# A change to a kernel

A Trainium2 kernel in raw Bass. Each change is traced through the code before it is run; then its result is given, and at the end why.

## The inputs

From the reference program:

~~~python
kernel_name = 'mk_conv_preact_d4_conv_nchw16_e4bbe3'
~~~

The reference program's inputs, by name, type and shape:

~~~text
x: float32 [16, 16, 256, 256]
L0_conv_weight: float32 [16, 16, 3, 3]
L1_conv_W1: float32 [4, 1, 3, 3]
L1_conv_b1: float32 [4]
L1_conv_Wred: float32 [1, 4, 1, 1]
L1_conv_bred: float32 [1]
L1_conv_Wspan: float32 [9, 1, 1, 1]
L1_conv_bspan: float32 [9]
L1_conv_W2: float32 [16, 64, 3, 3]
L1_conv_b2: float32 [16]
L1_conv_Weca: float32 [3]
L2_conv_w: float32 [16]
L2_conv_b: float32 [1]
~~~

## The kernel

This version passes the check below. Parts that the changes do not touch are left out, as marked.

~~~python
from contextlib import ExitStack
import concourse.bass as bass
from concourse import mybir
IMAGES, CHANNELS, SIDE = 16, 16, 256
FEATURES = 4
BLOCK = 8
BLOCKS = SIDE // BLOCK
HALF = BLOCKS // 2
PAD = SIDE + 2
PIXELS = SIDE * SIDE
PAIRS = BLOCKS // 2
P = 128
GROUPS = 4
ROW_N = CHANNELS * PAD
EULER = 2.718281828459045
XSLOTS = 2
WINDOW = 6
WINDOWS = 21
RING = 16
UNITS = 16
TAPS = 6
def window_pairs(s):
    if s == 0:
        return [(slot, slot) for slot in range(4)]
    if s == WINDOWS - 1:
        return [(slot, 3 * s + 1 + slot) for slot in range(4)]
    return [(slot, 3 * s + slot) for slot in range(1, 4)]
def last_window(u):
    return min((4 * u + 4) // 3, WINDOWS - 1)
def pass_table():
    table, done, steps = {}, 0, WINDOWS + 1
    ready = [TAPS * sum(last_window(u) + 3 <= s for u in range(UNITS)) for s in range(steps)]
    total, first = ready[-1], next(s for s in range(steps) if ready[s])
    for s in range(steps):
        for part in range(2):
            goal = (total * (2 * (s - first) + part + 1) + 2 * (steps - first) - 1) // (2 * (steps - first))
            upto = max(done, min(ready[s], goal))
            table[s, part] = [(k // TAPS, k % TAPS) for k in range(done, upto)]
# ... lines 39 to 41 left out
PASSES, REST = pass_table()
def build(nc, x, consts, n_scr, out):
    f32 = mybir.dt.float32
    ALU = mybir.AluOpType
    ACT = mybir.ActivationFunctionType
    AX = mybir.AxisListType
    ctx = ExitStack()
    with ctx:
        def sb(name, shape):
            return ctx.enter_context(nc.sbuf_tensor(name, shape, f32))
        def sem(name):
            return ctx.enter_context(nc.semaphore(name))
        xt = sb("xt", [P, XSLOTS * BLOCKS, PAD])
        rt = sb("rt", [P, 3, 2, GROUPS * PAD])
        hs = sb("hs", [P, 2 * BLOCK * PAD])
        near_t = sb("near_t", [P, RING, PAD])
        near_b = sb("near_b", [P, RING + 2, PAD])
        ft = sb("ft", [P, 2, GROUPS, PAD])
        fb = sb("fb", [P, 2, GROUPS, SIDE])
        ti = sb("ti", [P, 2, GROUPS, SIDE])
        qt = sb("qt", [P, 2, GROUPS, SIDE])
# ... lines 63 to 65 left out
        yt = ti[:, :, :, :].rearrange("p a g w -> p (a g w)").rearrange("p (k w) -> p k w", w=512)
        junk = [hs[:, SIDE * k:SIDE * (k + 1)] for k in range(16)]
        junk += [t[:, a, g, :] for t in (qt, fb) for a in range(2) for g in range(GROUPS)]
        ct = sb("ct", [P, 2, 512])
        w0 = sb("w0", [P, 4, P])
        w0s = sb("w0s", [P, 4, P])
        w1 = sb("w1", [P, 3, 32])
        wq = sb("wq", [P, 32])
        wab = sb("wab", [P, 2, 2, 3, 32])
        w2 = sb("w2", [P, 2, TAPS, 32])
# ... lines 76 to 79 left out
        bcol = sb("bcol", [P, 6])
# ... lines 81 to 83 left out
        mvh, gsh, tvh = sb("mvh", [P, 2]), sb("gsh", [P, 4]), sb("tvh", [P, 4])
# ... lines 85 to 112 left out
        psum = ctx.enter_context(nc.psum_tensor("psum", [P, 8, 512], f32))
# ... lines 114 to 116 left out
        x_wrapped = sem("x_wrapped")
# ... lines 118 to 126 left out
        r_loaded = [sem(f"r_{k}_loaded") for k in range(3)]
        f_summed, ft_made, fb_made = sem("f_summed"), sem("ft_made"), sem("fb_made")
        q_summed, q_made = sem("q_summed"), sem("q_made")
        ab_summed, ab_mult, ti_made = sem("ab_summed"), sem("ab_mult"), sem("ti_made")
        nt_loaded = [sem("near_t_even_loaded"), sem("near_t_odd_loaded")]
        nb_loaded = [sem("near_b_even_loaded"), sem("near_b_odd_loaded")]
        c_summed, c_used = sem("c_summed"), sem("c_used")
# ... lines 134 to 140 left out
        swap_summed, coef3_ready, out_stored = sem("swap_summed"), sem("coef3_ready"), sem("out_stored")
        out_made = [sem("out_top_made"), sem("out_bottom_made")]
        MADE = 6
        HALO_DMAS, OUT_DMAS, R_DMAS = 9, 8, 8
        def need(eng, on, value):
            if value > 0:
                eng.wait_ge(on, value)
        def landed(bottom, w):
            dmas = 0
            for v in range(w % 2, w + 1, 2):
                dmas += len(window_pairs(v % WINDOWS)) + (bottom and v % WINDOWS == 0)
            return 16 * dmas
        LANDED = [[landed(bottom, w) for w in range(IMAGES * WINDOWS)] for bottom in (False, True)]
        def blocks(img, b, n):
            at = (img % XSLOTS) * BLOCKS + b
            return xt[:, at:at + n, 1:SIDE + 1]
# ... lines 157 to 165 left out
        def _(sp):
# ... lines 167 to 172 left out
            def load_x(n, k):
                need(sp, x_loaded[k % 2], (n * (PAIRS // 2) + k // 2) * 32)
                for b in (2 * k, 2 * k + 1):
                    src = x[n:n + 1, :, b * BLOCK:(b + 1) * BLOCK, :]
                    sp.dma_start(xt[:, (n % XSLOTS) * BLOCKS + b, 1:SIDE + 1],
                                 bass.AP(src.tensor, src.offset, [[SIDE, BLOCK], [PIXELS, CHANNELS], [1, SIDE]])
                                 ).then_inc(x_loaded[k % 2], 16)
            def load_halo(n, half):
                b0 = (n % XSLOTS) * BLOCKS + half * HALF
                wrap = (n % XSLOTS) * BLOCKS + (1 - half) * (BLOCKS - 1)
                for dx in range(3):
                    up, down = 32 * dx, 32 * dx + 16
                    last, first, cols = xt[112:128, :, :], xt[0:16, :, :], slice(dx, dx + SIDE)
                    if half == 0:
                        parts = [(up, 1, last, b0, HALF - 1), (up, 0, last, wrap, 1), (down, 0, first, b0 + 1, HALF)]
                    else:
                        parts = [(up, 0, last, b0 - 1, HALF), (down, 0, first, b0 + 1, HALF - 1), (down, HALF - 1, first, wrap, 1)]
                    for at, b, rows, src, n_blocks in parts:
                        sp.dma_start(halo[half][at:at + 16, b:b + n_blocks, :],
                                     rows[:, src:src + n_blocks, cols]).then_inc(halo_loaded[half], 16)
            def near_top(i, s):
                w = i * WINDOWS + s
                sp.wait_ge(ti_made, w + 1)
                for slot, pair in window_pairs(s):
                    need(sp, c_summed, i * UNITS + ((pair - RING) // 4 + 1 if pair >= RING else 0))
                    sp.dma_start(near_t[:, pair % RING, 1:SIDE + 1], ti[slot::4, w % 2, :, :]).then_inc(nt_loaded[w % 2], 16)
            def phase_a(i, n):
                for s in range(WINDOWS + 1):
                    if s > 0:
                        near_top(i, s - 1)
                    if n is not None:
                        if s == 1:
                            need(sp, out_stored, i * OUT_DMAS * 16)
                        if 1 <= s <= PAIRS:
                            load_x(n, s - 1)
                        if s == PAIRS + 2:
                            sp.wait_ge(x_wrapped, (n + 1) * 2)
                            load_halo(n, 0)
                if n is not None:
                    sp.wait_ge(f_summed, (i + 1) * WINDOWS * 2)
                    load_halo(n, 1)
            def phase_b(t, n):
                if n is not None:
                    for k in range(4):
                        sp.wait_ge(n_made, n * 6 + (2, 4, 5, 6)[k])
                        sp.dma_start(n_scr[8 * BLOCK * k + 1:8 * BLOCK * (k + 1) + 1, :]
                                     .rearrange("(b r) (c w) -> (r c) b w", r=BLOCK, c=CHANNELS),
                                     n_stage[:, k % 2, 0:8, :]).then_inc(n_stored[k % 2], 16)
                if t is not None:
                    for half in range(2):
                        sp.wait_ge(out_made[half], (t + 1) * HALF)
                    for r in range(BLOCK):
                        at = (t % XSLOTS) * BLOCKS
                        sp.dma_start(out[t:t + 1, :, r:SIDE:BLOCK, :].rearrange("a c b w -> (a c) b w"),
                                     xt[16 * r:16 * r + 16, at:at + BLOCKS, 1:SIDE + 1]).then_inc(out_stored, 16)
# ... lines 228 to 238 left out
        def _(pool):
# ... lines 240 to 245 left out
            def rstd(img, k, src):
                pool.wait_ge(var_ready[k], img + 1)
                nc.gpsimd.tensor_tensor(rs[k][:, :], src[:, 2:4], expo[:, :], ALU.pow).then_inc(rstd_ready[k], 1)
            def load_r(i, s):
                w = i * WINDOWS + s
                need(pool, f_summed, 2 * (w - 2))
                for half in range(2):
                    for g in range(GROUPS):
                        src = n_scr[half * (SIDE // 2) + WINDOW * s:half * (SIDE // 2) + WINDOW * s + 10, g * GROUPS * PAD:]
                        pool.dma_start(rt[32 * g:32 * g + 30, w % 3, half, 0:GROUPS * PAD - 2],
                                       bass.AP(src.tensor, src.offset, [[ROW_N, 10], [1, 3], [1, GROUPS * PAD - 2]])
                                       ).then_inc(r_loaded[w % 3], 16)
            def near_bottom(i, s):
                w = i * WINDOWS + s
                pool.wait_ge(fb_made, 2 * w + 2)
                for slot, pair in window_pairs(s):
                    need(pool, c_summed, i * UNITS + ((pair - RING) // 4 + 1 if pair >= RING else 0))
                    kept = {0: [RING], 1: [1, RING + 1]}.get(pair, [pair % RING])
                    for at in kept:
                        pool.dma_start(near_b[:, at, 1:SIDE + 1], fb[slot::4, w % 2, :, :]).then_inc(nb_loaded[w % 2], 16)
            def phase_a(i, n):
                for half in range(2):
                    pool.wait_ge(n_stored[half], (i + 1) * 32)
                load_r(i, 0)
                load_r(i, 1)
                for s in range(WINDOWS + 1):
                    if s + 2 < WINDOWS:
                        load_r(i, s + 2)
                    if s > 0:
                        near_bottom(i, s - 1)
                    if n is not None and s == WINDOWS - 1:
                        rstd(n, 0, tvh)
            def phase_b(t, n):
                if t is not None:
                    pool.wait_ge(glog_ready, t + 1)
                    nc.gpsimd.tensor_tensor(gexp[:, :], euler[:, :], glog[:, :], ALU.pow).then_inc(gexp_ready, 1)
                    rstd(t, 2, tvt)
                if n is not None:
                    rstd(n, 1, tvh)
                if t is not None:
                    nc.gpsimd.memset(acc[:, :], 0.0).then_inc(acc_added, 1)
                    for k in range(PAIRS):
                        pool.wait_ge(acc_added, t * (PAIRS + 1) + k + 1)
                        pool.wait_ge(y_added, t * PAIRS + k + 1)
                        nc.gpsimd.tensor_tensor(acc[:, :].rearrange("p (b w) -> p b w", w=SIDE), acc[:, :].rearrange("p (b w) -> p b w", w=SIDE),
                                                blocks(t, 2 * k, 2), ALU.add).then_inc(acc_added, 1)
                    rstd(t, 3, tvt)
# ... lines 293 to 295 left out
        def _(pe):
            pe.wait_ge(consts_in, 144)
            pe.wait_ge(const_made, MADE)
            def group_stats(img, k, small, mv, mats):
                pe.wait_ge(stat_ready[k], img + 1)
                for m, mat in enumerate(mats):
                    last = nc.tensor.matmul(small[:, 2 * m:2 * m + 2], avg[:, mat, :], mv[:, :], start=True, stop=True)
                last.then_inc(group_ready[k], 1)
            def conv1(i, s, turn):
                w = i * WINDOWS + s
                if turn == 0:
                    pe.wait_ge(r_loaded[w % 3], (w // 3 + 1) * R_DMAS * 16)
                need(pe, ft_made, 2 * w + turn)
                need(pe, fb_made, 2 * w + turn)
                for half in range(2):
                    kind = 0 if half == 0 else 1 if s < WINDOWS - 1 else 2
                    for g in range(GROUPS):
                        for a in range(2):
                            row = 32 * (2 * turn + a)
                            last = nc.tensor.matmul(psum[32 * g:32 * g + 32, a, SIDE * half:SIDE * (half + 1)], w1[row:row + 30, kind, :],
                                                    rt[row:row + 30, w % 3, half, g * PAD:g * PAD + SIDE], start=True, stop=True)
                last.then_inc(f_summed, 1)
            def reduce(i, s):
                w = i * WINDOWS + s
                pe.wait_ge(fb_made, 2 * w + 2)
                need(pe, ti_made, w)
                for c in range(GROUPS):
                    for g in range(GROUPS):
                        last = nc.tensor.matmul(psum[32 * c:32 * c + 32, 4 + g, 0:SIDE], wq[32 * g:32 * g + 32, :],
                                                fb[32 * g:32 * g + 32, w % 2, c, :], start=True, stop=True)
                last.then_inc(q_summed, 1)
            def spans(i, s):
                w = i * WINDOWS + s
                pe.wait_ge(ft_made, 2 * w + 2)
                pe.wait_ge(q_made, w + 1)
                for k in range(2):
                    for dx in range(3):
                        for c in range(GROUPS):
                            for g in range(GROUPS):
                                last = nc.tensor.matmul(psum[32 * c:32 * c + 32, 4 + g, SIDE * k:SIDE * (k + 1)],
                                                        wab[32 * g:32 * g + 32, int(s == WINDOWS - 1), k, dx, :],
                                                        ft[32 * g:32 * g + 32, w % 2, c, dx:dx + SIDE], start=(dx == 0), stop=(dx == 2))
                last.then_inc(ab_summed, 1)
            def conv2(i, u, k):
                bank = psum[:, 2 + u % 2, :]
                if k == 0:
                    w = i * WINDOWS + last_window(u)
                    for v in (w - 1, w):
                        need(pe, nt_loaded[v % 2], LANDED[0][v])
                        need(pe, nb_loaded[v % 2], LANDED[1][v])
                    need(pe, c_used, i * UNITS + u - 1)
                for s in range(4):
                    ring, kind, v = ((near_t, 0, 2 * u + s) if s < 2 else (near_b, 1, 2 * u + s - 2))
                    tap = (k + 3 * kind) % TAPS
                    e, dx = tap // 3, tap % 3
                    rows = 32 * s
                    at = (2 * v + e + kind) % RING
                    if kind == 1 and v == 31:
                        step = 17 if e else 1
                        last = nc.tensor.matmul(bank[rows:rows + 32, :], w2[:, kind, tap, :], ring[:, at:at + step + 1:step, dx:dx + SIDE],
                                                start=(k == 0), stop=(k == TAPS - 1))
                    elif at + 1 < RING:
                        last = nc.tensor.matmul(bank[rows:rows + 32, :], w2[:, kind, tap, :], ring[:, at:at + 2, dx:dx + SIDE],
                                                start=(k == 0), stop=(k == TAPS - 1))
                    else:
                        for j, slot in enumerate((at, 0)):
                            last = nc.tensor.matmul(bank[rows:rows + 32, SIDE * j:SIDE * (j + 1)], w2[:, kind, tap, :],
                                                    ring[:, slot, dx:dx + SIDE], start=False, stop=(k == TAPS - 1 and j == 1))
                if u == UNITS - 1 and k == TAPS - 2:
                    for d in range(3):
                        nc.tensor.matmul(bank[32:64, SIDE:2 * SIDE], w2[:, 1, 3 + d, :], near_b[:, RING, d:d + SIDE], start=False, stop=False)
                        nc.tensor.matmul(bank[96:128, SIDE:2 * SIDE], w2[:, 0, d, :], near_t[:, 0, d:d + SIDE], start=False, stop=False)
                if k == TAPS - 1:
                    last.then_inc(c_summed, 1)
# ... lines 370 to 372 left out
            def head_bias(n):
                if n is not None:
                    pe.wait_ge(w0_ready, (n + 1) * 4)
                    for k in range(3):
                        nc.tensor.matmul(small_h[:, 8:9], w0s[:, k, :], gsh[:, 0:1], start=(k == 0), stop=False)
                    nc.tensor.matmul(small_h[:, 8:9], w0s[0:96, 3, :], gsh[0:96, 2:3], start=False, stop=True).then_inc(bias0_ready, 1)
            def tail_logit(t):
                pe.wait_ge(ti_made, (t + 1) * WINDOWS)
                pe.wait_ge(pool_ready, t + 1)
                nc.tensor.matmul(small_t[:, 0:1], avg[:, 4, :], pooled[:, 0:1], start=True, stop=True).then_inc(logit_ready, 1)
            def tail_bias(t):
                pe.wait_ge(wl_ready, (t + 1) * 2)
                nc.tensor.matmul(small_t[:, 4:5], wl[:, :], ab[:, 1:2], start=True, stop=True).then_inc(bias2_ready, 1)
            def phase_a(i, n):
                if i > 0:
                    pe.wait_ge(vs_made, i)
                    pe.wait_ge(y_used, i * PAIRS)
                for s in range(WINDOWS + 1):
                    if s < WINDOWS:
                        conv1(i, s, 0)
                    if s > 0:
                        spans(i, s - 1)
                    if s < WINDOWS:
                        conv1(i, s, 1)
                    for u, k in PASSES[s, 0]:
                        conv2(i, u, k)
                    if s < WINDOWS:
                        reduce(i, s)
                    for u, k in PASSES[s, 1]:
                        conv2(i, u, k)
                    if s == WINDOWS - 1:
                        pe.wait_ge(ft_made, (i + 1) * WINDOWS * 2)
                        head_groups(n)
                head_bias(n)
# ... lines 407 to 460 left out
        def _(act):
# ... lines 462 to 464 left out
            def features(i, s, turn):
                w = i * WINDOWS + s
                act.wait_ge(f_summed, 2 * w + turn + 1)
                if turn == 0:
                    need(act, ab_summed, w - 1)
                    need(act, q_summed, w - 1)
                    if w >= 2:
                        act.wait_ge(nb_loaded[w % 2], LANDED[1][w - 2])
                nc.scalar.activation(ft[:, w % 2, 2 * turn:2 * turn + 2, 1:SIDE + 1], psum[:, 0:2, 0:SIDE],
                                     ACT.Mish, bias=bcol[:, 3:4]).then_inc(ft_made, 1)
                col = 4 if s < WINDOWS - 1 else 5
                nc.scalar.activation(fb[:, w % 2, 2 * turn:2 * turn + 2, :], psum[:, 0:2, SIDE:2 * SIDE],
                                     ACT.Mish, bias=bcol[:, col:col + 1]).then_inc(fb_made, 1)
            def reduced(i, s):
                w = i * WINDOWS + s
                act.wait_ge(q_summed, w + 1)
                need(act, ti_made, w - 1)
                nc.scalar.activation(qt[:, w % 2, :, :], psum[:, 4:8, 0:SIDE], ACT.Relu, bias=bcol[:, 0:1]).then_inc(q_made, 1)
            def output(i, u):
                act.wait_ge(c_summed, i * UNITS + u + 1)
                nc.scalar.activation(ct[:, u % 2, :], psum[:, 2 + u % 2, :], ACT.Mish, bias=bcol[:, 2:3],
                                     accum_out=msum[:, u:u + 1]).then_inc(c_used, 1)
            def outputs(i, passes):
                for u, k in passes:
                    if k == TAPS - 1:
                        output(i, u)
# ... lines 491 to 497 left out
            def phase_a(i, n):
                for s in range(WINDOWS + 1):
                    if s < WINDOWS:
                        features(i, s, 0)
                        features(i, s, 1)
                    outputs(i, PASSES[s, 0])
                    if s < WINDOWS:
                        reduced(i, s)
                    outputs(i, PASSES[s, 1])
                    if n is not None and s == PAIRS + 2:
                        wrap(n)
            def phase_b(t, n):
                if t is not None:
                    outputs(t, REST)
                if n is not None:
                    act.wait_ge(n_coef, n + 1)
                    for k in range(4):
                        if k >= 2:
                            act.wait_ge(n_stored[k % 2], n * 32 + 16)
                        else:
                            nc.scalar.activation(n_stage[:, k, 0:8, 0:PAD:PAD - 1], zero[:, 0:16].rearrange("p (b w) -> p b w", w=2),
                                                 ACT.Copy).then_inc(n_made, 1)
                        nc.scalar.activation(n_stage[:, k % 2, 0:8, 1:SIDE + 1], blocks(n, 8 * k, 8),
                                             ACT.Identity, scale=sv_new[:, 2:3], bias=sv_new[:, 3:4]).then_inc(n_made, 1)
                if t is not None:
                    act.wait_ge(coef2_ready, t + 1)
                    for k in range(PAIRS):
                        act.wait_ge(y_summed, t * PAIRS + k + 1)
                        if k >= 4:
                            act.wait_ge(y_added, t * PAIRS + k - 3)
                        nc.scalar.activation(yt[:, k % 4, :], psum[:, 2 + k % 2, :],
                                             ACT.Identity, scale=inv[:, :], bias=binv[:, :]).then_inc(y_used, 1)
                        nc.scalar.activation(blocks(t, 2 * k, 2), blocks(t, 2 * k, 2),
                                             ACT.Identity, scale=ad[:, 0:1], bias=cst[:, :]).then_inc(x2_made, 1)
                    act.wait_ge(coef3_ready, t + 1)
                    for b in range(HALF, BLOCKS):
                        nc.scalar.activation(blocks(t, b, 1), blocks(t, b, 1), ACT.Identity,
                                             scale=osc[:, b:b + 1], bias=obi[:, b:b + 1]).then_inc(out_made[1], 1)
# ... lines 536 to 538 left out
        def _(dve):
            V = nc.vector
# ... lines 541 to 545 left out
            HEAD, TAIL = 0, 1
            def link(side, ins):
                linked[side] += 1
                ins.then_inc(chain[side], 1)
                dve.wait_ge(chain[side], linked[side])
# ... lines 551 to 567 left out
            def inverted(i, s):
                w = i * WINDOWS + s
                dve.wait_ge(q_made, w + 1)
                if w >= 2:
                    dve.wait_ge(nt_loaded[w % 2], LANDED[0][w - 2])
                dve.wait_ge(ab_summed, w + 1)
                V.tensor_tensor(ti[:, w % 2, :, :], psum[:, 4:8, 0:SIDE], qt[:, w % 2, :, :], ALU.mult).then_inc(ab_mult, 1)
                dve.wait_ge(ab_mult, w + 1)
                V.tensor_tensor(ti[:, w % 2, :, :], psum[:, 4:8, SIDE:2 * SIDE], ti[:, w % 2, :, :], ALU.add).then_inc(ti_made, 1)
            def x_moments(n, k):
                dve.wait_ge(x_loaded[k % 2], (n * (PAIRS // 2) + k // 2 + 1) * 32)
                V.bn_stats(bnx[:, k, :], blocks(n, 2 * k, 2)).then_inc(x_stats, 1)
# ... lines 580 to 588 left out
            def head_bias(n):
                dve.wait_ge(bias0_ready, n + 1)
                V.tensor_scalar(nb0[:, :], small_h[:, 8:9], -1.0, None, ALU.mult).then_inc(nb0_ready, 1)
# ... lines 592 to 615 left out
            def phase_a(i, n):
                for s in range(WINDOWS + 1):
                    if s > 0:
                        inverted(i, s - 1)
                    if n is not None:
                        if 3 <= s < 3 + PAIRS:
                            x_moments(n, s - 3)
                        if s == 3 + PAIRS:
                            head_moments(n)
                        if s == WINDOWS - 1:
                            head_weights(n)
                if n is not None:
                    head_bias(n)
# ... lines 629 to 737 left out
    w1 = np.zeros((P, 3, 32), np.float32)
    wq = np.zeros((P, 32), np.float32)
    wab = np.zeros((P, 2, 2, 3, 32), np.float32)
    w2 = np.zeros((P, 2, TAPS, 32), np.float32)
    bcol = np.zeros((P, 6), np.float32)
# ... lines 743 to 755 left out
    def paired(f, l, last):
        slot, par = divmod(l - 1 if last else l + 1, 2)
        return 8 * f + 4 * par + slot
    for g in range(GROUPS):
        at = 32 * g
# ... lines 761 to 816 left out
def kernel(x, L0_conv_weight, L1_conv_W1, L1_conv_b1, L1_conv_Wred, L1_conv_bred, L1_conv_Wspan, L1_conv_bspan,
# ... lines 818 to 826 left out
    x_ap = nc.dram_tensor("x_dram", [IMAGES, CHANNELS, SIDE, SIDE], f32, kind="ExternalInput").ap()
    consts = {}
    for name, a in _weights(*weights).items():
        arrays[name + "_dram"] = a
        consts[name] = nc.dram_tensor(name + "_dram", a.shape, f32, kind="ExternalInput").ap()
    n_scr = nc.dram_tensor("normalised", [SIDE + 2, ROW_N], f32, kind="Internal").ap()
    out = nc.dram_tensor("out_dram", [IMAGES, CHANNELS, SIDE, SIDE], f32, kind="ExternalOutput").ap()
# ... lines 834 to 837 left out
~~~

## The check

Each version is built for the chip and then run in the instruction-level simulator with its race detector on. The run must end, and the outputs must be finite and agree with the reference within bounds. A version can fail by a data race, a semaphore race, a deadlock, NaN or inf, wrong values, a read of memory that it has not written, or a refusal by the build. The simulator fills memory that was never written with NaN and refuses most reads of bytes that still belong to an earlier tile.

## Change 1, to the kernel above

~~~diff
--- before.py
+++ after.py
@@ -16,7 +16,9 @@
 XSLOTS = 2
 WINDOW = 6
 WINDOWS = 21
-RING = 16
+STEPS = (WINDOWS + 1) // 2
+PARTS = 4
+RING_T, RING_B = 16, 18
 UNITS = 16
 TAPS = 6
 def window_pairs(s):
@@ -28,14 +30,12 @@
 def last_window(u):
     return min((4 * u + 4) // 3, WINDOWS - 1)
 def pass_table():
-    table, done, steps = {}, 0, WINDOWS + 1
-    ready = [TAPS * sum(last_window(u) + 3 <= s for u in range(UNITS)) for s in range(steps)]
-    total, first = ready[-1], next(s for s in range(steps) if ready[s])
-    for s in range(steps):
-        for part in range(2):
-            goal = (total * (2 * (s - first) + part + 1) + 2 * (steps - first) - 1) // (2 * (steps - first))
-            upto = max(done, min(ready[s], goal))
-            table[s, part] = [(k // TAPS, k % TAPS) for k in range(done, upto)]
+    table, done = {}, 0
+    for d in range(STEPS + 1):
+        ready = TAPS * sum(last_window(u) // 2 + 2 <= d for u in range(UNITS))
+        for part in range(PARTS):
+            upto = done + -(-(ready - done) // (PARTS - part)) if part or ready - done > TAPS else done
+            table[d, part] = [(k // TAPS, k % TAPS) for k in range(done, upto)]
             done = upto
     rest = [(k // TAPS, k % TAPS) for k in range(done, UNITS * TAPS)]
     return table, rest
@@ -52,21 +52,20 @@
         def sem(name):
             return ctx.enter_context(nc.semaphore(name))
         xt = sb("xt", [P, XSLOTS * BLOCKS, PAD])
-        rt = sb("rt", [P, 3, 2, GROUPS * PAD])
+        rt = sb("rt", [P, 4, 2, GROUPS * PAD])
         hs = sb("hs", [P, 2 * BLOCK * PAD])
-        near_t = sb("near_t", [P, RING, PAD])
-        near_b = sb("near_b", [P, RING + 2, PAD])
-        ft = sb("ft", [P, 2, GROUPS, PAD])
-        fb = sb("fb", [P, 2, GROUPS, SIDE])
-        ti = sb("ti", [P, 2, GROUPS, SIDE])
-        qt = sb("qt", [P, 2, GROUPS, SIDE])
+        near_t = sb("near_t", [P, RING_T, PAD])
+        near_b = sb("near_b", [P, RING_B + 2, PAD])
+        ft = sb("ft", [P, GROUPS, 2, PAD])
+        fb = sb("fb", [P, GROUPS, 2, SIDE])
+        ti = sb("ti", [P, GROUPS, 2, SIDE])
+        qt = sb("qt", [P, GROUPS, 2, SIDE])
         halo = [hs[0:96, 0:HALF * SIDE].rearrange("p (b w) -> p b w", w=SIDE),
                 rt[0:96, :, :, :].rearrange("p a h w -> p (a h w)")[:, 0:HALF * SIDE].rearrange("p (b w) -> p b w", w=SIDE)]
         n_stage = hs[:, :].rearrange("p (a b w) -> p a b w", a=2, w=PAD)
-        yt = ti[:, :, :, :].rearrange("p a g w -> p (a g w)").rearrange("p (k w) -> p k w", w=512)
+        yt = ti[:, :, :, :].rearrange("p g a w -> p (g a w)").rearrange("p (k w) -> p k w", w=512)
         junk = [hs[:, SIDE * k:SIDE * (k + 1)] for k in range(16)]
-        junk += [t[:, a, g, :] for t in (qt, fb) for a in range(2) for g in range(GROUPS)]
-        ct = sb("ct", [P, 2, 512])
+        junk += [t[:, g, a, :] for t in (qt, fb) for g in range(GROUPS) for a in range(2)]
         w0 = sb("w0", [P, 4, P])
         w0s = sb("w0s", [P, 4, P])
         w1 = sb("w1", [P, 3, 32])
@@ -124,7 +123,7 @@
         l0_summed, l0_used = sem("l0_summed"), sem("l0_used")
         n_coef, n_made = sem("n_coef"), sem("n_made")
         n_stored = [sem("n_stored_even"), sem("n_stored_odd")]
-        r_loaded = [sem(f"r_{k}_loaded") for k in range(3)]
+        r_loaded = [sem(f"r_{k}_loaded") for k in range(2)]
         f_summed, ft_made, fb_made = sem("f_summed"), sem("ft_made"), sem("fb_made")
         q_summed, q_made = sem("q_summed"), sem("q_made")
         ab_summed, ab_mult, ti_made = sem("ab_summed"), sem("ab_mult"), sem("ti_made")
@@ -145,12 +144,17 @@
         def need(eng, on, value):
             if value > 0:
                 eng.wait_ge(on, value)
-        def landed(bottom, w):
+        def windows(d):
+            return range(2 * d, min(2 * d + 2, WINDOWS))
+        def landed(bottom, t):
             dmas = 0
-            for v in range(w % 2, w + 1, 2):
-                dmas += len(window_pairs(v % WINDOWS)) + (bottom and v % WINDOWS == 0)
+            for v in range(t % 2, t + 1, 2):
+                for s in windows(v % STEPS):
+                    dmas += len(window_pairs(s)) + (bottom and s == 0)
             return 16 * dmas
-        LANDED = [[landed(bottom, w) for w in range(IMAGES * WINDOWS)] for bottom in (False, True)]
+        LANDED = [[landed(bottom, t) for t in range(IMAGES * STEPS)] for bottom in (False, True)]
+        def loaded(t):
+            return 16 * R_DMAS * sum(len(windows(v % STEPS)) for v in range(t % 2, t + 1, 2))
         def blocks(img, b, n):
             at = (img % XSLOTS) * BLOCKS + b
             return xt[:, at:at + n, 1:SIDE + 1]
@@ -190,26 +194,27 @@
                     for at, b, rows, src, n_blocks in parts:
                         sp.dma_start(halo[half][at:at + 16, b:b + n_blocks, :],
                                      rows[:, src:src + n_blocks, cols]).then_inc(halo_loaded[half], 16)
-            def near_top(i, s):
-                w = i * WINDOWS + s
-                sp.wait_ge(ti_made, w + 1)
-                for slot, pair in window_pairs(s):
-                    need(sp, c_summed, i * UNITS + ((pair - RING) // 4 + 1 if pair >= RING else 0))
-                    sp.dma_start(near_t[:, pair % RING, 1:SIDE + 1], ti[slot::4, w % 2, :, :]).then_inc(nt_loaded[w % 2], 16)
+            def near_top(i, d):
+                t = i * STEPS + d
+                sp.wait_ge(ti_made, t + 1)
+                for s in windows(d):
+                    for slot, pair in window_pairs(s):
+                        need(sp, c_summed, i * UNITS + ((pair - RING_T) // 4 + 1 if pair >= RING_T else 0))
+                        sp.dma_start(near_t[:, pair % RING_T, 1:SIDE + 1], ti[slot::4, :, s % 2, :]).then_inc(nt_loaded[t % 2], 16)
             def phase_a(i, n):
-                for s in range(WINDOWS + 1):
-                    if s > 0:
-                        near_top(i, s - 1)
-                    if n is not None:
-                        if s == 1:
-                            need(sp, out_stored, i * OUT_DMAS * 16)
-                        if 1 <= s <= PAIRS:
-                            load_x(n, s - 1)
-                        if s == PAIRS + 2:
-                            sp.wait_ge(x_wrapped, (n + 1) * 2)
-                            load_halo(n, 0)
-                if n is not None:
-                    sp.wait_ge(f_summed, (i + 1) * WINDOWS * 2)
+                for d in range(STEPS + 1):
+                    if n is not None and d == 0:
+                        need(sp, out_stored, i * OUT_DMAS * 16)
+                    if n is not None and d < PAIRS // 2:
+                        load_x(n, 2 * d)
+                        load_x(n, 2 * d + 1)
+                    if d > 0:
+                        near_top(i, d - 1)
+                    if n is not None and d == PAIRS // 2 + 1:
+                        sp.wait_ge(x_wrapped, (n + 1) * 2)
+                        load_halo(n, 0)
+                if n is not None:
+                    sp.wait_ge(f_summed, (i + 1) * STEPS * 4)
                     load_halo(n, 1)
             def phase_b(t, n):
                 if n is not None:
@@ -246,35 +251,35 @@
             def rstd(img, k, src):
                 pool.wait_ge(var_ready[k], img + 1)
                 nc.gpsimd.tensor_tensor(rs[k][:, :], src[:, 2:4], expo[:, :], ALU.pow).then_inc(rstd_ready[k], 1)
-            def load_r(i, s):
-                w = i * WINDOWS + s
-                need(pool, f_summed, 2 * (w - 2))
-                for half in range(2):
-                    for g in range(GROUPS):
-                        src = n_scr[half * (SIDE // 2) + WINDOW * s:half * (SIDE // 2) + WINDOW * s + 10, g * GROUPS * PAD:]
-                        pool.dma_start(rt[32 * g:32 * g + 30, w % 3, half, 0:GROUPS * PAD - 2],
-                                       bass.AP(src.tensor, src.offset, [[ROW_N, 10], [1, 3], [1, GROUPS * PAD - 2]])
-                                       ).then_inc(r_loaded[w % 3], 16)
-            def near_bottom(i, s):
-                w = i * WINDOWS + s
-                pool.wait_ge(fb_made, 2 * w + 2)
-                for slot, pair in window_pairs(s):
-                    need(pool, c_summed, i * UNITS + ((pair - RING) // 4 + 1 if pair >= RING else 0))
-                    kept = {0: [RING], 1: [1, RING + 1]}.get(pair, [pair % RING])
-                    for at in kept:
-                        pool.dma_start(near_b[:, at, 1:SIDE + 1], fb[slot::4, w % 2, :, :]).then_inc(nb_loaded[w % 2], 16)
+            def load_r(i, d):
+                t = i * STEPS + d
+                need(pool, f_summed, 4 * (t - 1))
+                for s in windows(d):
+                    for half in range(2):
+                        for g in range(GROUPS):
+                            src = n_scr[half * (SIDE // 2) + WINDOW * s:half * (SIDE // 2) + WINDOW * s + 10, g * GROUPS * PAD:]
+                            pool.dma_start(rt[32 * g:32 * g + 30, 2 * (t % 2) + s % 2, half, 0:GROUPS * PAD - 2],
+                                           bass.AP(src.tensor, src.offset, [[ROW_N, 10], [1, 3], [1, GROUPS * PAD - 2]])
+                                           ).then_inc(r_loaded[t % 2], 16)
+            def near_bottom(i, d):
+                t = i * STEPS + d
+                pool.wait_ge(fb_made, 2 * t + 2)
+                for s in windows(d):
+                    for slot, pair in window_pairs(s):
+                        need(pool, c_summed, i * UNITS + ((pair - RING_B) // 4 + 1 if pair >= RING_B else 0))
+                        kept = {0: [RING_B], 1: [1, RING_B + 1]}.get(pair, [pair % RING_B])
+                        for at in kept:
+                            pool.dma_start(near_b[:, at, 1:SIDE + 1], fb[slot::4, :, s % 2, :]).then_inc(nb_loaded[t % 2], 16)
             def phase_a(i, n):
                 for half in range(2):
                     pool.wait_ge(n_stored[half], (i + 1) * 32)
                 load_r(i, 0)
-                load_r(i, 1)
-                for s in range(WINDOWS + 1):
-                    if s + 2 < WINDOWS:
-                        load_r(i, s + 2)
-                    if s > 0:
-                        near_bottom(i, s - 1)
-                    if n is not None and s == WINDOWS - 1:
-                        rstd(n, 0, tvh)
+                for d in range(STEPS):
+                    if d + 1 < STEPS:
+                        load_r(i, d + 1)
+                    near_bottom(i, d)
+                if n is not None:
+                    rstd(n, 0, tvh)
             def phase_b(t, n):
                 if t is not None:
                     pool.wait_ge(glog_ready, t + 1)
@@ -301,60 +306,64 @@
                 for m, mat in enumerate(mats):
                     last = nc.tensor.matmul(small[:, 2 * m:2 * m + 2], avg[:, mat, :], mv[:, :], start=True, stop=True)
                 last.then_inc(group_ready[k], 1)
-            def conv1(i, s, turn):
-                w = i * WINDOWS + s
-                if turn == 0:
-                    pe.wait_ge(r_loaded[w % 3], (w // 3 + 1) * R_DMAS * 16)
-                need(pe, ft_made, 2 * w + turn)
-                need(pe, fb_made, 2 * w + turn)
-                for half in range(2):
-                    kind = 0 if half == 0 else 1 if s < WINDOWS - 1 else 2
-                    for g in range(GROUPS):
-                        for a in range(2):
-                            row = 32 * (2 * turn + a)
-                            last = nc.tensor.matmul(psum[32 * g:32 * g + 32, a, SIDE * half:SIDE * (half + 1)], w1[row:row + 30, kind, :],
-                                                    rt[row:row + 30, w % 3, half, g * PAD:g * PAD + SIDE], start=True, stop=True)
+            def conv1(i, d, half, turn):
+                t = i * STEPS + d
+                if half == 1 and turn == 0:
+                    pe.wait_ge(r_loaded[t % 2], loaded(t))
+                need(pe, ft_made, 2 * t + (turn if half == 0 else 0))
+                need(pe, fb_made, 2 * t + (2 if half == 0 else turn))
+                n = len(windows(d))
+                kind = 0 if half == 0 else n == 1 and 2 or 1
+                for g in range(GROUPS):
+                    for a in range(2):
+                        row = 32 * (2 * turn + a)
+                        last = nc.tensor.matmul(psum[32 * g:32 * g + 32, a, 0:SIDE * n], w1[row:row + 30, kind, :],
+                                                rt[row:row + 30, 2 * (t % 2):2 * (t % 2) + n, half, g * PAD:g * PAD + SIDE], start=True, stop=True)
                 last.then_inc(f_summed, 1)
-            def reduce(i, s):
-                w = i * WINDOWS + s
-                pe.wait_ge(fb_made, 2 * w + 2)
-                need(pe, ti_made, w)
+            def reduce(i, d):
+                t = i * STEPS + d
+                pe.wait_ge(fb_made, 2 * t + 2)
+                need(pe, ti_made, t)
+                n = len(windows(d))
                 for c in range(GROUPS):
                     for g in range(GROUPS):
-                        last = nc.tensor.matmul(psum[32 * c:32 * c + 32, 4 + g, 0:SIDE], wq[32 * g:32 * g + 32, :],
-                                                fb[32 * g:32 * g + 32, w % 2, c, :], start=True, stop=True)
+                        last = nc.tensor.matmul(psum[32 * c:32 * c + 32, 4 + g, 0:SIDE * n], wq[32 * g:32 * g + 32, :],
+                                                fb[32 * g:32 * g + 32, c, 0:n, :], start=True, stop=True)
                 last.then_inc(q_summed, 1)
-            def spans(i, s):
-                w = i * WINDOWS + s
-                pe.wait_ge(ft_made, 2 * w + 2)
-                pe.wait_ge(q_made, w + 1)
-                for k in range(2):
-                    for dx in range(3):
-                        for c in range(GROUPS):
-                            for g in range(GROUPS):
-                                last = nc.tensor.matmul(psum[32 * c:32 * c + 32, 4 + g, SIDE * k:SIDE * (k + 1)],
-                                                        wab[32 * g:32 * g + 32, int(s == WINDOWS - 1), k, dx, :],
-                                                        ft[32 * g:32 * g + 32, w % 2, c, dx:dx + SIDE], start=(dx == 0), stop=(dx == 2))
+            def spans(i, d, part):
+                t = i * STEPS + d
+                if part == 0:
+                    pe.wait_ge(ft_made, 2 * t + 2)
+                    pe.wait_ge(q_made, t + 1)
+                else:
+                    pe.wait_ge(ab_mult, t + 1)
+                n = len(windows(d))
+                for dx in range(3):
+                    for c in range(GROUPS):
+                        for g in range(GROUPS):
+                            last = nc.tensor.matmul(psum[32 * c:32 * c + 32, 4 + g, 0:SIDE * n], wab[32 * g:32 * g + 32, int(n == 1), part, dx, :],
+                                                    ft[32 * g:32 * g + 32, c, 0:n, dx:dx + SIDE], start=(dx == 0), stop=(dx == 2))
                 last.then_inc(ab_summed, 1)
             def conv2(i, u, k):
                 bank = psum[:, 2 + u % 2, :]
                 if k == 0:
-                    w = i * WINDOWS + last_window(u)
-                    for v in (w - 1, w):
-                        need(pe, nt_loaded[v % 2], LANDED[0][v])
-                        need(pe, nb_loaded[v % 2], LANDED[1][v])
+                    t = i * STEPS + last_window(u) // 2
+                    for v in (t - 1, t):
+                        if v >= 0:
+                            pe.wait_ge(nt_loaded[v % 2], LANDED[0][v])
+                            pe.wait_ge(nb_loaded[v % 2], LANDED[1][v])
                     need(pe, c_used, i * UNITS + u - 1)
                 for s in range(4):
-                    ring, kind, v = ((near_t, 0, 2 * u + s) if s < 2 else (near_b, 1, 2 * u + s - 2))
+                    ring, slots, kind, v = ((near_t, RING_T, 0, 2 * u + s) if s < 2 else (near_b, RING_B, 1, 2 * u + s - 2))
                     tap = (k + 3 * kind) % TAPS
                     e, dx = tap // 3, tap % 3
                     rows = 32 * s
-                    at = (2 * v + e + kind) % RING
+                    at = (2 * v + e + kind) % slots
                     if kind == 1 and v == 31:
-                        step = 17 if e else 1
+                        step = RING_B + e - at
                         last = nc.tensor.matmul(bank[rows:rows + 32, :], w2[:, kind, tap, :], ring[:, at:at + step + 1:step, dx:dx + SIDE],
                                                 start=(k == 0), stop=(k == TAPS - 1))
-                    elif at + 1 < RING:
+                    elif at + 1 < slots:
                         last = nc.tensor.matmul(bank[rows:rows + 32, :], w2[:, kind, tap, :], ring[:, at:at + 2, dx:dx + SIDE],
                                                 start=(k == 0), stop=(k == TAPS - 1))
                     else:
@@ -363,7 +372,7 @@
                                                     ring[:, slot, dx:dx + SIDE], start=False, stop=(k == TAPS - 1 and j == 1))
                 if u == UNITS - 1 and k == TAPS - 2:
                     for d in range(3):
-                        nc.tensor.matmul(bank[32:64, SIDE:2 * SIDE], w2[:, 1, 3 + d, :], near_b[:, RING, d:d + SIDE], start=False, stop=False)
+                        nc.tensor.matmul(bank[32:64, SIDE:2 * SIDE], w2[:, 1, 3 + d, :], near_b[:, RING_B, d:d + SIDE], start=False, stop=False)
                         nc.tensor.matmul(bank[96:128, SIDE:2 * SIDE], w2[:, 0, d, :], near_t[:, 0, d:d + SIDE], start=False, stop=False)
                 if k == TAPS - 1:
                     last.then_inc(c_summed, 1)
@@ -377,31 +386,39 @@
                         nc.tensor.matmul(small_h[:, 8:9], w0s[:, k, :], gsh[:, 0:1], start=(k == 0), stop=False)
                     nc.tensor.matmul(small_h[:, 8:9], w0s[0:96, 3, :], gsh[0:96, 2:3], start=False, stop=True).then_inc(bias0_ready, 1)
             def tail_logit(t):
-                pe.wait_ge(ti_made, (t + 1) * WINDOWS)
+                pe.wait_ge(ti_made, (t + 1) * STEPS)
                 pe.wait_ge(pool_ready, t + 1)
                 nc.tensor.matmul(small_t[:, 0:1], avg[:, 4, :], pooled[:, 0:1], start=True, stop=True).then_inc(logit_ready, 1)
             def tail_bias(t):
                 pe.wait_ge(wl_ready, (t + 1) * 2)
                 nc.tensor.matmul(small_t[:, 4:5], wl[:, :], ab[:, 1:2], start=True, stop=True).then_inc(bias2_ready, 1)
+            def second(i, d, part):
+                for u, k in PASSES[d, part]:
+                    conv2(i, u, k)
             def phase_a(i, n):
                 if i > 0:
                     pe.wait_ge(vs_made, i)
                     pe.wait_ge(y_used, i * PAIRS)
-                for s in range(WINDOWS + 1):
-                    if s < WINDOWS:
-                        conv1(i, s, 0)
-                    if s > 0:
-                        spans(i, s - 1)
-                    if s < WINDOWS:
-                        conv1(i, s, 1)
-                    for u, k in PASSES[s, 0]:
-                        conv2(i, u, k)
-                    if s < WINDOWS:
-                        reduce(i, s)
-                    for u, k in PASSES[s, 1]:
-                        conv2(i, u, k)
-                    if s == WINDOWS - 1:
-                        pe.wait_ge(ft_made, (i + 1) * WINDOWS * 2)
+                for d in range(STEPS + 1):
+                    if d > 0:
+                        spans(i, d - 1, 0)
+                    if d < STEPS:
+                        conv1(i, d, 1, 0)
+                    second(i, d, 0)
+                    if d < STEPS:
+                        conv1(i, d, 1, 1)
+                    second(i, d, 1)
+                    if d > 0:
+                        spans(i, d - 1, 1)
+                    if d < STEPS:
+                        conv1(i, d, 0, 0)
+                    second(i, d, 2)
+                    if d < STEPS:
+                        reduce(i, d)
+                        conv1(i, d, 0, 1)
+                    second(i, d, 3)
+                    if d == STEPS - 1:
+                        pe.wait_ge(ft_made, (i + 1) * STEPS * 2)
                         head_groups(n)
                 head_bias(n)
             def layer0(n, q):
@@ -462,27 +479,34 @@
             act.wait_ge(consts_in, 144)
             act.wait_ge(const_made, MADE)
             nc.scalar.preload_act_table_set("mish")
-            def features(i, s, turn):
-                w = i * WINDOWS + s
-                act.wait_ge(f_summed, 2 * w + turn + 1)
+            def top(i, d, turn):
+                t = i * STEPS + d
+                n = len(windows(d))
+                act.wait_ge(f_summed, 4 * t + turn + 3)
                 if turn == 0:
-                    need(act, ab_summed, w - 1)
-                    need(act, q_summed, w - 1)
-                    if w >= 2:
-                        act.wait_ge(nb_loaded[w % 2], LANDED[1][w - 2])
-                nc.scalar.activation(ft[:, w % 2, 2 * turn:2 * turn + 2, 1:SIDE + 1], psum[:, 0:2, 0:SIDE],
+                    need(act, ab_summed, 2 * t)
+                nc.scalar.activation(ft[:, 2 * turn:2 * turn + 2, 0:n, 1:SIDE + 1],
+                                     psum[:, 0:2, 0:SIDE * n].rearrange("p a (s w) -> p a s w", w=SIDE),
                                      ACT.Mish, bias=bcol[:, 3:4]).then_inc(ft_made, 1)
-                col = 4 if s < WINDOWS - 1 else 5
-                nc.scalar.activation(fb[:, w % 2, 2 * turn:2 * turn + 2, :], psum[:, 0:2, SIDE:2 * SIDE],
-                                     ACT.Mish, bias=bcol[:, col:col + 1]).then_inc(fb_made, 1)
-            def reduced(i, s):
-                w = i * WINDOWS + s
-                act.wait_ge(q_summed, w + 1)
-                need(act, ti_made, w - 1)
-                nc.scalar.activation(qt[:, w % 2, :, :], psum[:, 4:8, 0:SIDE], ACT.Relu, bias=bcol[:, 0:1]).then_inc(q_made, 1)
+            def bottom(i, d, turn):
+                t = i * STEPS + d
+                n = len(windows(d))
+                act.wait_ge(f_summed, 4 * t + turn + 1)
+                if turn == 0 and t > 0:
+                    act.wait_ge(q_summed, t)
+                    act.wait_ge(nb_loaded[(t - 1) % 2], LANDED[1][t - 1])
+                nc.scalar.activation(fb[:, 2 * turn:2 * turn + 2, 0:n, :], psum[:, 0:2, 0:SIDE * n].rearrange("p a (s w) -> p a s w", w=SIDE),
+                                     ACT.Mish, bias=bcol[:, 5 if n == 1 else 4:6 if n == 1 else 5]).then_inc(fb_made, 1)
+            def reduced(i, d):
+                t = i * STEPS + d
+                n = len(windows(d))
+                act.wait_ge(q_summed, t + 1)
+                need(act, ab_mult, t)
+                nc.scalar.activation(qt[:, :, 0:n, :], psum[:, 4:8, 0:SIDE * n].rearrange("p g (s w) -> p g s w", w=SIDE),
+                                     ACT.Relu, bias=bcol[:, 0:1]).then_inc(q_made, 1)
             def output(i, u):
                 act.wait_ge(c_summed, i * UNITS + u + 1)
-                nc.scalar.activation(ct[:, u % 2, :], psum[:, 2 + u % 2, :], ACT.Mish, bias=bcol[:, 2:3],
+                nc.scalar.activation(psum[:, 2 + u % 2, :], psum[:, 2 + u % 2, :], ACT.Mish, bias=bcol[:, 2:3],
                                      accum_out=msum[:, u:u + 1]).then_inc(c_used, 1)
             def outputs(i, passes):
                 for u, k in passes:
@@ -496,15 +520,21 @@
                 nc.scalar.activation(xt[:, b, 0:1], xt[:, b, SIDE:SIDE + 1], ACT.Copy).then_inc(x_wrapped, 1)
                 nc.scalar.activation(xt[:, b, SIDE + 1:SIDE + 2], xt[:, b, 1:2], ACT.Copy).then_inc(x_wrapped, 1)
             def phase_a(i, n):
-                for s in range(WINDOWS + 1):
-                    if s < WINDOWS:
-                        features(i, s, 0)
-                        features(i, s, 1)
-                    outputs(i, PASSES[s, 0])
-                    if s < WINDOWS:
-                        reduced(i, s)
-                    outputs(i, PASSES[s, 1])
-                    if n is not None and s == PAIRS + 2:
+                for d in range(STEPS + 1):
+                    if d < STEPS:
+                        bottom(i, d, 0)
+                    outputs(i, PASSES[d, 0])
+                    if d < STEPS:
+                        bottom(i, d, 1)
+                    outputs(i, PASSES[d, 1])
+                    if d < STEPS:
+                        top(i, d, 0)
+                    outputs(i, PASSES[d, 2])
+                    if d < STEPS:
+                        reduced(i, d)
+                        top(i, d, 1)
+                    outputs(i, PASSES[d, 3])
+                    if n is not None and d == PAIRS // 2 + 1:
                         wrap(n)
             def phase_b(t, n):
                 if t is not None:
@@ -565,15 +595,20 @@
                 link(side, last)
                 V.tensor_scalar(tv[:, 2:2 + sets], tv[:, 0:sets], -1.0, 1e-5, ALU.mult, ALU.add).then_inc(var_ready[k], 1)
                 dve.wait_ge(rstd_ready[k], img + 1)
-            def inverted(i, s):
-                w = i * WINDOWS + s
-                dve.wait_ge(q_made, w + 1)
-                if w >= 2:
-                    dve.wait_ge(nt_loaded[w % 2], LANDED[0][w - 2])
-                dve.wait_ge(ab_summed, w + 1)
-                V.tensor_tensor(ti[:, w % 2, :, :], psum[:, 4:8, 0:SIDE], qt[:, w % 2, :, :], ALU.mult).then_inc(ab_mult, 1)
-                dve.wait_ge(ab_mult, w + 1)
-                V.tensor_tensor(ti[:, w % 2, :, :], psum[:, 4:8, SIDE:2 * SIDE], ti[:, w % 2, :, :], ALU.add).then_inc(ti_made, 1)
+            def inverted(i, d, part):
+                t = i * STEPS + d
+                n = len(windows(d))
+                dst = ti[:, :, 0:n, :]
+                src = psum[:, 4:8, 0:SIDE * n].rearrange("p g (s w) -> p g s w", w=SIDE)
+                dve.wait_ge(ab_summed, 2 * t + part + 1)
+                if part == 0:
+                    dve.wait_ge(q_made, t + 1)
+                    if t > 0:
+                        dve.wait_ge(nt_loaded[(t - 1) % 2], LANDED[0][t - 1])
+                    V.tensor_tensor(dst, src, qt[:, :, 0:n, :], ALU.mult).then_inc(ab_mult, 1)
+                else:
+                    dve.wait_ge(ab_mult, t + 1)
+                    V.tensor_tensor(dst, src, dst, ALU.add).then_inc(ti_made, 1)
             def x_moments(n, k):
                 dve.wait_ge(x_loaded[k % 2], (n * (PAIRS // 2) + k // 2 + 1) * 32)
                 V.bn_stats(bnx[:, k, :], blocks(n, 2 * k, 2)).then_inc(x_stats, 1)
@@ -614,15 +649,16 @@
                 dve.wait_ge(bias2_ready, t + 1)
                 link(TAIL, V.tensor_scalar(nb2[:, :], small_t[:, 4:5], bcol[:, 1:2], None, ALU.add))
             def phase_a(i, n):
-                for s in range(WINDOWS + 1):
-                    if s > 0:
-                        inverted(i, s - 1)
+                for d in range(STEPS + 1):
+                    for part in range(2):
+                        if d > 0:
+                            inverted(i, d - 1, part)
+                        if n is not None and 1 <= d <= PAIRS // 2:
+                            x_moments(n, 2 * (d - 1) + part)
                     if n is not None:
-                        if 3 <= s < 3 + PAIRS:
-                            x_moments(n, s - 3)
-                        if s == 3 + PAIRS:
+                        if d == PAIRS // 2 + 1:
                             head_moments(n)
-                        if s == WINDOWS - 1:
+                        if d == STEPS - 1:
                             head_weights(n)
                 if n is not None:
                     head_bias(n)
~~~

### Trace

1. Hunks in order.
- Constants: STEPS=11, PARTS=4, RING_T=16, RING_B=18.
- `pass_table`: four parts per step.
- Buffers: `rt` has 4 slots, `near_b` 20; `ft`, `fb`, `ti`, `qt` become [P, GROUPS, 2, ...]; `yt` and `junk` re-sliced; `ct` dropped.
- Semaphores: `r_loaded` has 2; `windows`, `landed`, `loaded` count per step.
- SP: `near_top`, `load_x`, halo loads regrouped.
- Pool: `load_r`, `near_bottom`, and `rstd(n, 0)` moved behind the loop.
- PE: `conv1` by half, `reduce`, two-part `spans`, `conv2` rings, loop order.
- ACT: `top`, `bottom`, `reduced`, in-place `output`.
- DVE: `inverted` in two parts, `x_moments` two per step.

2. Space. In bytes per partition: xt 66048, rt 33024, hs 16512, near_t 16512, near_b 20640, ft 8256, fb+ti+qt 24576, w0+w0s 4096, w1+wq+wab+w2 3584. The sum is 193248. The Trainium skill's SBUF page gives about 208 KiB, or 212992. Growth is 8256+2064-4096=6224. Small tensors are left out, so the total cannot be formed, but nothing printed exceeds the room.

3. Pass table. `last_window(u)//2` for u=0..15 is 0,1,2,2,3,4,4,5,6,6,7,8,8,9,10,10. Units ready by d=2..11: 1,2,4,5,7,8,10,11,13,14. Part 3 divides by 1, so every ready pass is issued in its step. At d=2, 6 passes are not above TAPS, so part 0 is empty and the others take 2 each. REST holds units 14 and 15.

4. Banks 0 and 1. PE increments `f_summed` as bottom 0, bottom 1, top 0, top 1. ACT waits 4t+1, 4t+2, 4t+3, 4t+4, which matches. `conv1` waits (ft, fb) are (2t,2t), (2t,2t+1), (2t,2t+2), (2t+1,2t+2), so each overwrite follows the ACT read. Row tiles for a=0 and a=1 write different banks, and turns are separated by the ACT waits, so two row tiles never meet in one bank.

5. Banks 4 to 7. `reduce(t)` waits `ti_made` t. `spans(t,0)` waits `q_made` t+1. `spans(t,1)` waits `ab_mult` t+1, after DVE read the first result. DVE waits `ab_summed` 2t+1 then 2t+2. Each bank gets row tile g only, with one accumulation group per quadrant, so `start=(dx == 0)` clears nobody else's bits.

6. Does single buffering of `ft`, `fb`, `qt`, `ti` expose a write? `ft`: `need(act, ab_summed, 2 * t)` covers both spans of t-1. `fb`: `q_summed` t covers reduce, and `nb_loaded` at `LANDED[1][t - 1]` covers the DMAs. `qt`: `ab_mult` t. `ti`: `nt_loaded` at `LANDED[0][t - 1]`. Each is closed, since DMA reads are finished once the full count has landed.

7. Does that create a cycle at the bottom? ACT `bottom(d,0)` needs `near_bottom(d-1)`, whose largest pair is 6d, needing c_summed (6d-18)//4+1. For d=3..10 this is 1,2,4,5,7,8,10,11; units finished by the end of step d-1 are 1,2,4,5,7,8,10,11. Equal every time, so it is tight but sufficient. Last step: pair 64 needs 12, with 13 done at d=10.

8. The top ring: `near_top(d)` needs (6d-10)//4+1, for d=2..9: 1,3,4,6,7,9,10,12. Its landing is needed by `inverted(d+1,0)`, in PE's step d+2, when ready(d+1) = 2,4,5,7,8,10,11,13 are done. Step 10 needs 13 against 14. Passes at step d' wait for step d'-2, whose top results come from spans part 1 in step d'-1. No cycle.

9. Ring contents. Bottom unit u reads pairs 4u+1..4u+5, so pair q is last used by (q-1)//4; the wait covers q//4. Top unit u reads 4u..4u+4 and the wait is exact. For v=31: e=0 gives at=63%18=9, step 9, slots 9 and 18; e=1 gives at=10, step 9, slots 10 and 19. Those match `kept`. Size 20 bounds the slice.

10. Could the split branch with `start=False` meet k=0? At k=0 top has at=2v mod 16 and bottom has 2v+2 mod 18, both even; the branch needs 15 or 17. It cannot.

11. `load_r`: step t+1 overwrites slots of t-1, after `f_summed` reaches 4t, meaning all conv1 of t-1. `loaded(t)` counts 8 DMAs per window, so t=0 gives 256 and t=10 adds 128, one window only. Slots 2*(t%2)+s%2 match the moving operand. It reads columns up to 1030, as loaded. `halo[1]` lies in rt and is written after `f_summed` (i+1)*44, all 11 steps.

12. Semaphore races. `nt_loaded` increments of t+2 are issued after `ti_made` t+3, behind DVE waits for t and t+1. `nb_loaded` is likewise behind `bottom` waits. `r_loaded` of t+2 follows conv1 of t, which waited. Partial counts of two steps never mix.

13. `rstd(n, 0)` now follows `near_bottom(i,10)`, while DVE reaches `head_weights` at d=10, before `inverted(10)`. The Pool needs `fb_made` 22 of this image and c_summed 12. PE step 10 needs `ti_made` 10, which DVE issues before `head_weights`, and landings up to step 8. So Pool reaches `rstd`. The body of `head_weights` is left out.

14. In-place `output` writes fp32 into bank 2+u%2, legal for ScalarE per the Trainium skill's PSUM page. `conv2` of u+2 waits `c_used` for u and begins with start=True, so the ACT value is overwritten. ACT and PE loops list the parts in the same order, so `c_used` never waits on later PE work.

15. SP: `load_x` for k=2d, 2d+1 at d=0..7; `x_moments` at d=1..8. `out_stored` is still waited before the first load. `load_halo(n,0)` at d=9 awaits `wrap` at ACT d=9, which needs no later SP work on the printed lines.

16. Who writes the `ft` pad columns, and who uses `junk`, is left out. `yt` writes by ACT come after unit 15, whose passes waited for landings 9 and 10. `junk` keeps 32 slices of 256. `head_groups` still waits for the last `ft_made`, now behind the last bottom read as well.

17. The riskiest access is the `fb` overwrite in `bottom`, closed by `act.wait_ge(nb_loaded[(t - 1) % 2], LANDED[1][t - 1])`, with the deadlock margin of step 7 exactly met. No printed line yields a fault, so a pass is forecast, with residual risk in the omitted tail code and space.

Verdict before the run: it passes the check (chance of passing: 82 in 100).

### Result

The version passed the check. It also gave the right result on a Trainium2 chip.

## Why change 1 passed

A near version deadlocked:

~~~text
DeadlockException: Deadlock detected!
simulate(): machine quiescent with 44 timeline(s) still parked — deadlock:
  core 0 I-11384: parked on SemWait { wait: SyncWait { sync_type: semaphore, id: 142, ant_name: Some("fb_made"), wait_mode: sem_ge_imm, wait_value: Some(17), wait_reg: None }, receive_overhead_ns: 29 }
  core 0 I-263: parked on SemWait { wait: SyncWait { sync_type: semaphore, id: 147, ant_name: Some("ti_made"), wait_mode: sem_ge_imm, wait_value: Some(8), wait_reg: None }, receive_overhead_ns: 0 }
[cut]
~~~

From that version to this one (the hunks that bear on the fault; 2 others are left out):

~~~diff
--- before.py
+++ after.py
@@ -19,5 +19,5 @@
 STEPS = (WINDOWS + 1) // 2
 PARTS = 4
-RING = 16
+RING_T, RING_B = 16, 18
 UNITS = 16
 TAPS = 6
@@ -31,11 +31,9 @@
     return min((4 * u + 4) // 3, WINDOWS - 1)
 def pass_table():
-    table, done, steps = {}, 0, STEPS + 1
-    ready = [TAPS * sum(last_window(u) // 2 + 2 <= d for u in range(UNITS)) for d in range(steps)]
-    total, first = ready[-1], next(d for d in range(steps) if ready[d])
-    for d in range(steps):
+    table, done = {}, 0
+    for d in range(STEPS + 1):
+        ready = TAPS * sum(last_window(u) // 2 + 2 <= d for u in range(UNITS))
         for part in range(PARTS):
-            goal = -(-total * (PARTS * (d - first) + part + 1) // (PARTS * (steps - first)))
-            upto = max(done, min(ready[d], goal))
+            upto = done + -(-(ready - done) // (PARTS - part)) if part or ready - done > TAPS else done
             table[d, part] = [(k // TAPS, k % TAPS) for k in range(done, upto)]
             done = upto
@@ -57,6 +55,6 @@
         rt = sb("rt", [P, 4, 2, GROUPS * PAD])
         hs = sb("hs", [P, 2 * BLOCK * PAD])
-        near_t = sb("near_t", [P, RING, PAD])
-        near_b = sb("near_b", [P, RING + 2, PAD])
+        near_t = sb("near_t", [P, RING_T, PAD])
+        near_b = sb("near_b", [P, RING_B + 2, PAD])
         ft = sb("ft", [P, GROUPS, 2, PAD])
         fb = sb("fb", [P, GROUPS, 2, SIDE])
@@ -269,6 +267,6 @@
                 for s in windows(d):
                     for slot, pair in window_pairs(s):
-                        need(pool, c_summed, i * UNITS + ((pair - RING) // 4 + 1 if pair >= RING else 0))
-                        kept = {0: [RING], 1: [1, RING + 1]}.get(pair, [pair % RING])
+                        need(pool, c_summed, i * UNITS + ((pair - RING_B) // 4 + 1 if pair >= RING_B else 0))
+                        kept = {0: [RING_B], 1: [1, RING_B + 1]}.get(pair, [pair % RING_B])
                         for at in kept:
                             pool.dma_start(near_b[:, at, 1:SIDE + 1], fb[slot::4, :, s % 2, :]).then_inc(nb_loaded[t % 2], 16)
@@ -357,14 +355,14 @@
                     need(pe, c_used, i * UNITS + u - 1)
                 for s in range(4):
-                    ring, kind, v = ((near_t, 0, 2 * u + s) if s < 2 else (near_b, 1, 2 * u + s - 2))
+                    ring, slots, kind, v = ((near_t, RING_T, 0, 2 * u + s) if s < 2 else (near_b, RING_B, 1, 2 * u + s - 2))
                     tap = (k + 3 * kind) % TAPS
                     e, dx = tap // 3, tap % 3
                     rows = 32 * s
-                    at = (2 * v + e + kind) % RING
+                    at = (2 * v + e + kind) % slots
                     if kind == 1 and v == 31:
-                        step = 17 if e else 1
+                        step = RING_B + e - at
                         last = nc.tensor.matmul(bank[rows:rows + 32, :], w2[:, kind, tap, :], ring[:, at:at + step + 1:step, dx:dx + SIDE],
                                                 start=(k == 0), stop=(k == TAPS - 1))
-                    elif at + 1 < RING:
+                    elif at + 1 < slots:
                         last = nc.tensor.matmul(bank[rows:rows + 32, :], w2[:, kind, tap, :], ring[:, at:at + 2, dx:dx + SIDE],
                                                 start=(k == 0), stop=(k == TAPS - 1))
~~~

The tightest place is a cycle at the bottom ring. `bottom(0, 8, 0)` waits for `LANDED[1][7]`. The last of those copies, pair 48, waits on `c_summed`. PE must supply that count before `conv1(0, 8, 1, 1)`, which needs `fb_made` 17.

With `RING = 16` pair 48 needs (48-16)//4+1 = 9 units, or 54 passes. The near version's table has 48 passes by the end of step 7. Its part 0 of step 8 stops at ceil(84*25/40) = 53, one pass short of unit 8. PE therefore parks on `fb_made` 17, exactly the printed value. `ti_made` 8 would come from DVE's `inverted(0, 7, 1)`, which waits for `spans(0, 7, 1)`, later in that PE step, so its waiter follows. Which engine each printed id belongs to is likely, not named.

With `RING_B = 18` the need is (48-18)//4+1 = 8, and `ready` at step 7 is 8 units. For steps 3 to 10 the needs 1,2,4,5,7,8,10,11 equal the units finished one step earlier.

The ring size is what decides. The new table with 16 slots (not run) would fail by count at step 4: 3 units needed, 15 passes issued. By count the old table with 18 slots meets these bottom waits (not run). The rule, that a slot's release must not depend on passes queued behind the consumer's own wait, comes from the code's waits; the message confirms it.

The trace in hindsight. The forecast was right. Step 7 decided it: "tight but sufficient" recounts exactly, with pair 6d and needs 1,2,4,5,7,8,10,11 against the same units finished. Step 8's top-ring counts and step 9's slots 9/18 and 10/19 also recount. Steps 13, 15 and 16 rested partly on left-out lines (`head_weights`, `wrap`, the `ft` pad columns, the users of `junk`), and step 2 left the space total open. The pass settles those doubts for the build and the simulator, and the reported chip run gave the right result.

To carry over. When a double buffer becomes single and a ring feeds from it, compare for every step the units each ring copy must await with the passes issued ahead of the wait that the copy releases. One missing pass is enough to deadlock.
